# A change to a kernel

A Trainium2 kernel in Tile. Each change is traced through the code before it is run; then its result is given, and at the end why.

## The inputs

The reference program's inputs, by name, type and shape:

~~~text
x: float32 [4, 256, 64, 64]
L0_conv_smooth_w: float32 [256, 256, 3, 3]
L0_conv_smooth_b: float32 [256]
L0_conv_gn1_w: float32 [256]
L0_conv_gn1_b: float32 [256]
L0_conv_g_w: float32 [128, 256]
L0_conv_g_b: float32 [128]
L0_conv_theta_w: float32 [128, 256]
L0_conv_theta_b: float32 [128]
L0_conv_phi_w: float32 [128, 256]
L0_conv_phi_b: float32 [128]
L0_conv_w_w: float32 [256, 128]
L0_conv_w_b: float32 [256]
L0_conv_gn2_w: float32 [256]
L0_conv_gn2_b: float32 [256]
L1_conv_g_norm: float32 [1, 256, 1, 1]
L1_conv_w_qkv: float32 [384, 256]
L1_conv_w_out: float32 [256, 128]
L1_conv_b_out: float32 [256]
L1_conv_g_out: float32 [1, 256, 1, 1]
L2_conv_Wd1: float32 [8, 256]
L2_conv_bd1: float32 [8]
L2_conv_Wd2: float32 [2304, 8]
L2_conv_bd2: float32 [2304]
L2_conv_Wp1: float32 [8, 256]
L2_conv_bp1: float32 [8]
L2_conv_Wp2: float32 [65536, 8]
L2_conv_bp2: float32 [65536]
L2_conv_bias: float32 [256]
L3_conv_experts: float32 [4, 256, 256, 1, 1]
L3_conv_w1: float32 [64, 256]
L3_conv_w2: float32 [4, 64]
~~~

## The kernel

This version passes the check below. Parts that the changes do not touch are left out, as marked.

~~~python
from contextlib import ExitStack
import concourse.bass as bass
import concourse.tile as tile
from concourse import mybir
from concourse.masks import make_identity
from concourse._compat import with_exitstack
F32 = mybir.dt.float32
AF = mybir.ActivationFunctionType
ALU = mybir.AluOpType
AX = mybir.AxisListType
P = 128
NH = 2
HW = 64
N = HW * HW
CH = 1024
RB = 8
HEADS, HD = 4, 32
HID = HEADS * HD
R = 8
NE = 4
EH = 64
NQ = N // 512
GUARD_MAX, NORM2_MAX = (1e28, 1e25), 3600.0
# ... lines 24 to 37 stand in the diff
            for n in part:
                credit += n * self.rate
# ... lines 40 to 50 stand in the diff
    nc = tc.nc
    B = x.shape[0]
    cp = ctx.enter_context(tc.tile_pool(name="const", bufs=1))
    wk = ctx.enter_context(tc.tile_pool(name="work", bufs=1))
    sp = ctx.enter_context(tc.tile_pool(name="small", bufs=2))
    pp = ctx.enter_context(tc.tile_pool(name="ps", bufs=1, space=bass.MemoryType.PSUM))
    def k4(name):
        return wk.tile([P, CH], F32, tag="k4", name=name, bufs=10)
    pool4 = k4
    def k2(name):
        return wk.tile([P, 512], F32, tag="k2", name=name, bufs=6)
    def junk():
        return wk.tile([P, 512], F32, tag="junk", name="junk")
    def bank(name):
        return pp.tile([P, 512], F32, tag="bank", name=name, bufs=8)
    def tt(o, a, b, op):
        nc.vector.tensor_tensor(o, a, b, op)
    def stt(o, a, s, b, op0, op1):
        nc.vector.scalar_tensor_tensor(o, a, s, b, op0, op1)
    def add_by_dma(o, i):
        nc.gpsimd.dma_start(out=o, in_=i, accum_op=ALU.add)
    xp = cp.tile([P, NH, HW + 2, HW], F32, name="xp")
    big = cp.tile([P, NH, N], F32, name="big")
    tpg = cp.tile([P, 3, N], F32, name="tpg")
    ra = cp.tile([P, NH, IY, HW + 2], F32, name="ra")
# ... lines 76 to 82 stand in the diff
    nc.gpsimd.memset(ra[:, :, :, HW + 1:HW + 2], 0.0)
    def load_x(b):
        for h in range(NH):
            for q in range(2):
                rows = bass.ts(q, HW // 2)
                nc.sync.dma_start(out=xin[:, h, rows, :],
                                  in_=x[b, bass.ts(h, P), bass.ts(q, N // 2)].rearrange("p (y x) -> p y x", x=HW))
    load_x(0)
    def resident(name, src):
        t = cp.tile(list(src.shape), F32, name=name)
        nc.sync.dma_start(out=t, in_=src)
        return t
    bigf = big.rearrange("p h n -> p (h n)")
# ... lines 96 to 121 left out
    def block_average(name, k):
        member = sp.tile([P, P // k], F32, name=name + "_m", bufs=1)
# ... lines 124 to 136 left out
    ps = bank("ps_wn")
# ... lines 138 to 141 left out
    wmax = sp.tile([P, 1], F32, name="wmax", bufs=1)
    nc.vector.tensor_reduce(wmax, ps[:, 0:2 * HID], AX.X, ALU.max)
    for side in range(2):
        nc.vector.tensor_scalar(guard[:, side, B * NQ:B * NQ + 1], wmax, GUARD_MAX[side] / NORM2_MAX, None, ALU.mult)
    filters = tc.dram_tile([TY, NH, P, TX, NH, P], F32, name="filters")
    def transform_filter():
        taps = wc_s.rearrange("p h (i j) o -> p h i j o", i=3)
        across = bigf[:, NW:NW + 2 * NH * 3 * NH * P].rearrange("p (k h i o) -> p k h i o", k=2, h=NH, i=3)
        s = rt.rearrange("p h y x -> p (h y x)")[:, 0:NH * 3 * NH * P].rearrange("p (h i o) -> p h i o", h=NH, i=3)
        u = tpg.rearrange("p k n -> p (k n)").rearrange("p (a b h o) -> p a b h o", a=TY, b=TX, h=NH)
        for h in range(NH):
            tt(s[:, h], taps[:, h, :, 0], taps[:, h, :, 2], ALU.add)
            tt(across[:, 0, h], s[:, h], taps[:, h, :, 1], ALU.add)
            tt(across[:, 1, h], s[:, h], taps[:, h, :, 1], ALU.subtract)
        for b in range(TX):
            f = 0.5 if b in (1, 2) else 1.0
            w = [across[:, b - 1, :, i, :] if b in (1, 2) else taps[:, :, i, 0 if b == 0 else 2] for i in range(3)]
# ... lines 159 to 175 left out
    def stats_tile():
        return sp.tile([P, NH, 8, 6], F32, name="st")
    def group_finish(st, avg, eps, shift=None):
        mv = sp.tile([P, NH, 2], F32, name="mv")
        for h in range(NH):
            nc.vector.bn_aggr(mv[:, h, :], st[:, h, :, :].rearrange("p c s -> p (c s)"))
        if shift is not None:
            tt(mv[:, :, 0], mv[:, :, 0], shift, ALU.add)
        yield 1
        pm = bank("pm")
# ... lines 186 to 193 left out
        pv = bank("pv")
        nc.tensor.matmul(pv[:, 0:NH], avg, ev, start=True, stop=True)
        rstd = sp.tile([P, NH], F32, name="rstd")
# ... lines 197 to 199 left out
    def norm_bias(gm, rstd, shift):
        nb = sp.tile([P, NH], F32, name="nb")
        tt(nb, shift, gm, ALU.subtract)
        tt(nb, nb, rstd, ALU.mult)
        return nb
    def affine(gm, rstd, gw, gb, before, factor):
        sc = sp.tile([P, NH], F32, name="sc")
        sh = sp.tile([P, NH], F32, name="sh")
        tt(sc, rstd, gw, ALU.mult)
        tt(sh, before, gm, ALU.subtract)
        tt(sh, sh, sc, ALU.mult)
        tt(sh, sh, gb, ALU.add)
        if factor != 1.0:
            nc.vector.tensor_scalar(sc, sc, factor, None, ALU.mult)
            nc.vector.tensor_scalar(sh, sh, factor, None, ALU.mult)
        return sc, sh
    def negated(gm, rstd):
        nb = sp.tile([P, NH], F32, name="nb")
        stt(nb, gm, -1.0, rstd, ALU.mult, ALU.mult)
        return nb
    xs_d = tc.dram_tile([B, NH, P, N], F32, name="xs_d")
    wy_d = tc.dram_tile([B, NH, P, N], F32, name="wy_d")
    image = big.rearrange("p h (i k x) -> p h i k x", k=MY, x=HW)
    def rows_of(k, h=None):
        sel = slice(k, k + MY * (IY - 1) + 1, MY)
        return xp[:, :, sel, :] if h is None else xp[:, h, sel, :]
    def down(a):
        A, T = ra[:, :, :, 1:HW + 1], rt
        mul, add, sub = ALU.mult, ALU.add, ALU.subtract
# ... lines 229 to 239 left out
    def across(k):
        def col(j):
            return ra[:, :, :, j:j + MX * (IX - 1) + 1:MX]
        v = k4("v")
# ... lines 244 to 246 left out
    def convolve(w, b):
        st = stats_tile()
        for h in range(NH):
            for c in range(8):
                nc.vector.bn_stats(st[:, h, c, :], xin[:, h, bass.ts(c, RB), :].rearrange("p y x -> p (y x)"))
                yield 0.3
        _, gm, rstd = yield from group_finish(st, avg8, 1e-5)
        nb = negated(gm, rstd)
        for q in range(4):
            rows = bass.ts(q, HW // 4)
            nc.vector.tensor_scalar(xin[:, 0, rows, :], xin[:, 0, rows, :], gm[:, 0:1], rstd[:, 0:1],
                                    ALU.subtract, ALU.mult)
            nc.scalar.activation(xin[:, 1, rows, :], xin[:, 1, rows, :], AF.Identity,
                                 bias=nb[:, 1:2], scale=rstd[:, 1:2])
            yield 0.5
        st = stats_tile()
        def stats(k):
            for oh in range(NH):
                for s in range(2):
                    nc.vector.bn_stats(st[:, oh, 2 * k + s, :], image[:, oh, bass.ts(s, IY // 2), k, :])
        PRODUCTS = [(a, k) for a in range(TY) for k in (1, 2, 0, 3)]
        def load_filters(i):
            res = []
            for oh in range(NH):
                u = wk.tile([P, NH, P], F32, tag="u", name="u", bufs=4)
                nc.sync.dma_start(out=u, in_=filters[PRODUCTS[i][0], oh, :, PRODUCTS[i][1]])
                res.append(u)
            return res
        us = load_filters(0)
        for h in range(NH):
            nc.sync.dma_start(out=xs_d[b, h], in_=x[b, bass.ts(h, P), :])
        dst, one = [None] * NH, [None] * NH
        def products(a, k, v, u):
            ps = [bank("ps_conv") for _ in range(NH)]
            for oh in range(NH):
                for h in range(NH):
                    nc.tensor.matmul(ps[oh], u[oh][:, h, :], v[:, bass.ts(h, 512)], start=(h == 0), stop=(h == NH - 1))
                if k == 1:
                    one[oh] = k2("one").rearrange("p (y x) -> p y x", x=IX)
                    nc.scalar.copy(one[oh], ps[oh].rearrange("p (y x) -> p y x", x=IX))
            if k != 1:
                w.later(1, lambda: joined(a, k, ps))
        def joined(a, k, ps):
            for oh in range(NH):
                p = ps[oh].rearrange("p (y x) -> p y x", x=IX)
                if k == 2:
                    dst[oh] = image[:, oh, :, a, :] if a in (0, 1, 3) else k4("t").rearrange("p (y x) -> p y x", x=HW)
                even, odd = dst[oh][:, :, 0::2], dst[oh][:, :, 1::2]
# ... lines 295 to 297 left out
                elif k == 0:
# ... lines 299 to 301 left out
            if k == 3:
                for oh in range(NH):
                    w.later(1, lambda oh=oh, t=dst[oh]: rows_joined(a, oh, t))
                if a == 4:
                    for j in range(3):
                        w.later(2 + j, lambda j=j: stats(j))
        def rows_joined(a, oh, t):
            y0, y1, y2, y3 = (image[:, oh, :, j, :] for j in range(MY))
            if a == 2:
                tt(y2, y1, t, ALU.add)
                tt(y1, y1, t, ALU.subtract)
                tt(y0, y0, y2, ALU.add)
            elif a == 4:
                both = k4("both").rearrange("p (y x) -> p y x", x=HW)
                tt(both, y3, t, ALU.add)
                tt(y3, y3, t, ALU.subtract)
                tt(y0, y0, both, ALU.add)
# ... lines 319 to 321 left out
            elif a == 5:
                tt(y3, y3, t, ALU.add)
        for i, (a, k) in enumerate(PRODUCTS):
# ... lines 325 to 331 left out
            w.later(1, lambda a=a, k=k, v=v, u=u: products(a, k, v, u))
            yield 0.9
        yield from w.pending()
        stats(3)
        bias = vec_s[:, V_SB, :]
        _, gm, rstd = yield from group_finish(st, avg32, 1e-5, bias)
        sc, sh = affine(gm, rstd, vec_s[:, V_G1W, :], vec_s[:, V_G1B, :], bias, 1.0)
        for c in range(N // CH):
            cols = bass.ts(c, CH)
            for h in range(NH):
                nc.scalar.activation(big[:, h, cols], big[:, h, cols], AF.Relu, bias=sh[:, h:h + 1], scale=sc[:, h:h + 1])
                w.later(1, lambda h=h, cols=cols: add_by_dma(xs_d[b, h, :, cols], big[:, h, cols]))
                yield 0.3
    def project():
        for c in range(N // 512):
            cols = bass.ts(c, 512)
            for k in (1, 0):
                ps = bank("ps_tp")
                for h in range(NH):
                    nc.tensor.matmul(ps, wtpg_s[:, h, k, :], big[:, h, cols], start=(h == 0), stop=(h == NH - 1))
                nc.scalar.activation(tpg[:, k, cols], ps, AF.Identity, bias=btp_s[:, k:k + 1])
            ps = bank("ps_g").rearrange("p (j o) -> p j o", o=P)
            for j in range(4):
                for h in range(NH):
                    nc.tensor.matmul(ps[:, j, :], big[:, h, bass.ts(4 * c + j, P)], wtpg_s[:, h, 2, :],
# ... lines 357 to 359 left out
    NM = N // CH * 4
    wy_stats = {}
    def attend(b):
        probs, todo = {}, []
        st = wy_stats[b] = sp.tile([P, NH, 8, 6], F32, name="wy_st")
        def logits(i):
            q, m = divmod(i, NM)
            pr = k4("pr")
            for s in range(2):
                pf = bank("pf")
# ... lines 370 to 372 left out
        def ended(q, py, tot):
            at = b * NQ + q
            inv = wk.tile([P, 512], F32, tag="inv", name="inv")
            nc.vector.scalar_tensor_tensor(inv, tot[:, 0:512], 1.0, tot[:, 512:CH], ALU.mult, ALU.add,
                                           accum_out=guard[:, 0, at:at + 1])
            yield
            pss = bank("pss")
# ... lines 380 to 385 left out
            nc.scalar.activation(junk(), inv, AF.Copy, accum_out=guard[:, 1, at:at + 1])
            wt = k4("wt").rearrange("p (h n) -> p h n", h=NH)
            for h in range(NH):
                ps = bank("ps_wy")
                nc.tensor.matmul(ps, ww_s[:, bass.ts(h, P)], yt, start=True, stop=True)
                nc.scalar.copy(wt[:, h, :], ps)
            yield
            for h in range(NH):
                nc.vector.bn_stats(st[:, h, q, :], wt[:, h, :])
            nc.sync.dma_start(out=wy_d[b].rearrange("h p n -> p h n")[:, :, bass.ts(q, 512)], in_=wt)
        logits(0)
        for i in range(NQ * NM):
            q, m = divmod(i, NM)
            if m == 0:
                py = bank("py")
                tot = k4("tot")
# ... lines 402 to 405 left out
                                 start=(m == 0 and s == 0), stop=(m == NM - 1 and s == 1))
            if m == 1:
                tt(tot, probs[i - 1], probs[i], ALU.add)
            elif m > 1:
                tt(tot, tot, probs[i], ALU.add)
            for t in todo:
                next(t, None)
            if m == NM - 1:
                todo = [ended(q, py, tot)]
                next(todo[0])
            yield i + 1 < NQ * NM
# ... lines 417 to 447 stand in the diff
        NC = N // 512
        def normed(c):
            cols = bass.ts(c, 512)
            xg = k4("xg").rearrange("p (h n) -> p h n", h=NH)
            for h in range(NH):
                nc.scalar.activation(xg[:, h, :], big[:, h, cols], AF.Identity, bias=nb[:, h:h + 1], scale=rstd[:, h:h + 1])
            sq = k4("sq").rearrange("p (h n) -> p h n", h=NH)
            nc.scalar.activation(sq, xg, AF.Square)
            s2 = k2("s2")
            tt(s2, sq[:, 0, :], sq[:, 1, :], ALU.add)
            return xg, s2
        def norms(s2):
            ps = bank("ps_ss")
            for j in range(4):
                nc.tensor.matmul(ps[:, j:j + 1], s2[:, bass.ts(j, P)], ones[:, 0:1], start=True, stop=True)
            rinv = sp.tile([P, 4], F32, name="rinv", bufs=4)
# ... lines 464 to 466 left out
        def qkv(xg, rinv):
            qk = k4("qk").rearrange("p (j o) -> p j o", j=4)
            v1 = k4("v1")[:, 0:4 * (P + 1)].rearrange("p (j o) -> p j o", j=4)
            nc.gpsimd.memset(v1[:, :, P:P + 1], 1.0)
            for j in range(4):
                ps = bank("ps_qkv")
# ... lines 473 to 475 left out
                nc.scalar.activation(qk[:, j, :], ps[:, 0:2 * HID], AF.Exp, scale=rinv[:, j:j + 1])
                nc.scalar.activation(v1[:, j, 0:P], ps[:, 2 * HID:3 * HID], AF.Copy, scale=rinv[:, j:j + 1])
                yield 0.125
            q = qk[:, :, 0:HID].rearrange("p j (g d) -> p j g d", d=HD)
            qs = sp.tile([P, 4, HEADS], F32, name="qs", bufs=3)
# ... lines 481 to 484 left out
        def context(c, qk, v1):
            pt = bank("ps_qt")
            for j in range(4):
                nc.tensor.transpose(pt[:, bass.ts(j, P)], qk[:, j, 0:HID], ident)
            nc.scalar.copy(qT[:, bass.ts(c, 512)], pt)
# ... lines 490 to 492 left out
        ahead = normed(0)
        yield 1
        ready = ahead[0], norms(ahead[1])
        last = None
        for c in range(NC):
            if c + 1 < NC:
                ahead = normed(c + 1)
            yield 0.5
            if last is not None:
                context(c - 1, *last)
            last = yield from qkv(*ready)
            if c + 1 < NC:
                ready = ahead[0], norms(ahead[1])
        yield 1
        context(NC - 1, *last)
# ... lines 508 to 512 left out
        pt = bank("ps_cm")
        nc.tensor.transpose(pt[:, 0:P], cm, ident)
        cmT = k2("cmT")[:, 0:P]
        nc.scalar.copy(cmT, pt[:, 0:P])
        yield 1
        pw = bank("ps_w2")
# ... lines 519 to 522 left out
        st = stats_tile()
        def outputs(c):
            zr = sp.tile([P, 4], F32, name="zr", bufs=3)
            banks = []
            for s in range(2):
                ps = bank("ps_o").rearrange("p (j o) -> p j o", j=2)
                for j in range(2):
                    nc.tensor.matmul(ps[:, j, :], qT[:, bass.ts(4 * c + 2 * s + j, P)], w2, start=True, stop=True)
                for j in range(2):
                    nc.scalar.activation(junk()[:, 0:NH * P], ps[:, j, :], AF.Square, accum_out=zr[:, 2 * s + j:2 * s + j + 1])
                banks.append(ps)
            nc.vector.tensor_scalar(zr, zr, 1e-24, None, ALU.max)
            rsqrt(zr, zr)
            return zr, banks
# ... lines 537 to 542 stand in the diff
            cols = bass.ts(c, 512)
            for h in range(NH):
                pt = bank("ps_zt")
                for j in range(4):
                    nc.tensor.transpose(pt[:, bass.ts(j, P)], z[:, j, bass.ts(h, P)], ident)
                stt(big[:, h, cols], pt, gains[:, 1, h:h + 1], big[:, h, cols], ALU.mult, ALU.add)
                nc.vector.bn_stats(st[:, h, c, :], big[:, h, cols])
        last = None
        for c in range(NC):
            zb = outputs(c)
            yield 0.6
            if last is not None:
                added(c - 1, last)
            last = scaled(*zb)
            yield 0.6
        yield 1
        added(NC - 1, last)
        return st
    TAPS = [(i, j) for i in range(3) for j in range(3) if (i, j) != (1, 1)]
    def generated(w, b, big, k4, st, sh, diag):
        _, gm, rstd = yield from group_finish(st, avg8, 1e-5, sh)
        nb = norm_bias(gm, rstd, sh)
        off = sp.tile([P, NH], F32, name="off")
        tt(off, gm, sh, ALU.subtract)
# ... lines 567 to 569 left out
        pb1 = bank("ps_b1")
        for h in range(NH):
            nc.tensor.matmul(pb1[0:2 * R, 0:1], w1n[:, h, :], off[:, h:h + 1], start=(h == 0), stop=(h == NH - 1))
        b1n = sp.tile([2 * R, 1], F32, name="b1n")
        tt(b1n, b1_s, pb1[0:2 * R, 0:1], ALU.subtract)
        hs = sp.tile([2 * R, 8], F32, name="hs")
        pk = k2("pk")
        nc.sync.dma_start(out=pk, in_=bp2)
        def load_wp2(j):
            t = pool4("wp2").rearrange("p (r o) -> p r o", r=2)
            nc.sync.dma_start(out=t, in_=wp2[:, bass.ts(j, 2), :])
            return t
        for c in range(N // 512):
            ps = bank("ps_h")
            for h in range(NH):
                nc.tensor.matmul(ps[0:2 * R, :], w1n[:, h, :], big[:, h, bass.ts(c, 512)],
# ... lines 586 to 593 stand in the diff
        pd = sp.tile([2 * R, 2 * R], F32, name="pd")
        nc.vector.tensor_scalar(pd, ident[0:2 * R, 0:2 * R], pooled, 1.0 / N, ALU.mult, ALU.mult)
        yield 1
        ppl = bank("ps_pool")
        nc.tensor.matmul(ppl[:, 0:2 * R], ones[0:2 * R, :], pd, start=True, stop=True)
        pb = sp.tile([P, 2 * R], F32, name="pb")
        nc.vector.tensor_copy(pb, ppl[:, 0:2 * R])
        dkp = k2("dkp")[:, 0:NH * 9 * R].rearrange("p (k r) -> p k r", r=R)
        tt(dkp, wd2_s, pb[:, 0:R].unsqueeze(1).to_broadcast([P, NH * 9, R]), ALU.mult)
        dk = sp.tile([P, NH * 9], F32, name="dk")
        nc.vector.tensor_reduce(dk, dkp, AX.X, ALU.add)
        tt(dk, dk, bd2_s, ALU.add)
        st = stats_tile()
        rows = CH // HW
        PARTS = [(c, h) for c in range(N // CH) for h in range(NH)]
        def centre(i):
            c, h = PARTS[i]
            t = k4("dw")
            k = h * 9 + 4
            nc.scalar.activation(t.rearrange("p (y x) -> p y x", x=HW), xin[:, h, bass.ts(c, rows), :], AF.Copy, scale=dk[:, k:k + 1])
            return t
        def pointwise(c, s, dw):
            res = []
            for oh in range(NH):
                ps = bank("ps_pw")
                for h in range(NH):
                    nc.tensor.matmul(ps, pk[:, h * NH * P + oh * P:h * NH * P + (oh + 1) * P], dw[h][:, bass.ts(s, 512)],
                                     start=(h == 0), stop=(h == NH - 1))
                res.append(ps)
            w.later(1, lambda: pointwise_added(2 * c + s, res))
        def pointwise_added(c, res):
            cols = bass.ts(c, 512)
            for oh in range(NH):
                tt(big[:, oh, cols], res[oh], big[:, oh, cols], ALU.add)
                nc.vector.bn_stats(st[:, oh, c, :], big[:, oh, cols])
        def taps(i):
            c, h = PARTS[i]
            dst = dw[i].rearrange("p (y x) -> p y x", x=HW)
            for ty, tx in TAPS:
                dx = tx - 1
                x0, x1 = max(0, -dx), min(HW, HW - dx)
                k = h * 9 + 3 * ty + tx
# ... lines 636 to 655 stand in the diff
        dw = {mine[0]: centre(mine[0])}
        slices = [load_wp2(0), load_wp2(1)]
# ... lines 658 to 666 stand in the diff
                    if j % 2 == 1 and j // 2 + 2 < R // 2:
                        slices.append(load_wp2(j // 2 + 2))
# ... lines 669 to 674 stand in the diff
        yield 2
        yield from w.pending()
# ... lines 677 to 687 stand in the diff
        pool = sp.tile([P, NH], F32, name="rpool")
        tt(pool, mv[:, :, 0], gm, ALU.subtract)
        tt(pool, pool, rstd, ALU.mult)
        yield 1
        ph = bank("ps_hid")
        for h in range(NH):
            nc.tensor.matmul(ph[0:EH, 0:1], rw1_s[:, h, :], pool[:, h:h + 1], start=(h == 0), stop=(h == NH - 1))
        hid = sp.tile([EH, 1], F32, name="hid")
        nc.vector.tensor_scalar(hid, ph[0:EH, 0:1], 0.0, None, ALU.max)
        hb = k2("hb")[0:EH, 0:P]
        nc.vector.tensor_scalar(hb, ones[0:EH, :], hid, None, ALU.mult)
        yield 1
        pl = bank("ps_log")
        nc.tensor.matmul(pl[:, 0:NE], hb, rw2_s, start=True, stop=True)
        nm = sp.tile([P, 1], F32, name="lnm")
        nc.vector.tensor_reduce(nm, pl[:, 0:NE], AX.X, ALU.max, negate=True)
        al = sp.tile([P, NE], F32, name="al")
        asum = sp.tile([P, 1], F32, name="asum")
        nc.scalar.activation(al, pl[:, 0:NE], AF.Exp, bias=nm, accum_out=asum)
        nc.vector.reciprocal(asum, asum)
        nc.vector.tensor_scalar(al, al, asum, None, ALU.mult)
        wm = k2("wm")
        for j in range(NE):
            if j == 0:
                nc.vector.tensor_scalar(wm, ex[j // 2][:, j % 2, :], al[:, 0:1], None, ALU.mult)
# ... lines 713 to 747 stand in the diff
            for part in parts:
                yield from part(w)
# ... lines 750 to 755 stand in the diff
        count = iter(range(1 << 20))
        def take(name):
            i = next(count)
            return pool(name) if i % 2 else spare[i // 2 % len(spare)]
        return take
    transform_filter()
    run(Chain(lambda w: convolve(w, 0)).steps())
    run(project())
    E = mybir.EngineType
    with tc.manual_schedule(engines={E.PE, E.Activation, E.DVE, E.Pool, E.SP}):
        for b in range(B - 1):
            attention = attend(b)
# ... lines 768 to 784 stand in the diff
    nc = tc.nc
    B = x.shape[0]
    cp = ctx.enter_context(tc.tile_pool(name="const", bufs=1))
    slots = ctx.enter_context(tc.tile_pool(name="slots", bufs=9))
    tp = ctx.enter_context(tc.tile_pool(name="trans", bufs=2))
    sp = ctx.enter_context(tc.tile_pool(name="small", bufs=3))
    psf = ctx.enter_context(tc.tile_pool(name="psf", bufs=2, space=bass.MemoryType.PSUM))
    pst = ctx.enter_context(tc.tile_pool(name="pst", bufs=2, space=bass.MemoryType.PSUM))
    psa = ctx.enter_context(tc.tile_pool(name="psa", bufs=2, space=bass.MemoryType.PSUM))
    def slot(name):
        return slots.tile([P, N], F32, tag="slot", name=name)
    def wide(name):
        return psf.tile([P, CH], F32, tag="wide", name=name)
    def bank(name):
        return pst.tile([P, 512], F32, tag="bank", name=name)
    def acc(name):
        return psa.tile([P, 512], F32, tag="acc", name=name)
    def load_x(b):
        halves = []
        for h in range(NH):
            t = slot(f"x_{b}_{h}")
            for q in range(2):
                cols = bass.ts(q, N // 2)
                nc.sync.dma_start(out=t[:, cols], in_=x[b, h * P:(h + 1) * P, cols])
            halves.append(t)
# ... lines 810 to 853 left out
    def group_stats(src, avg, eps):
        st = sp.tile([P, NH, 8, 6], F32, name="st")
        mv = sp.tile([P, NH, 2], F32, name="mv")
        for h in range(NH):
            for c in range(8):
                nc.vector.bn_stats(st[:, h, c, :], src[h][:, bass.ts(c, 512)])
            nc.vector.bn_aggr(mv[:, h, :], st[:, h, :, :].rearrange("p c s -> p (c s)"))
# ... lines 861 to 870 left out
        rstd = sp.tile([P, NH], F32, name="rstd")
# ... lines 872 to 875 left out
    def affine(gm, rstd, gw, gb, factor):
        sc = sp.tile([P, NH], F32, name="sc")
        sh = sp.tile([P, NH], F32, name="sh")
        nc.vector.tensor_tensor(sc, rstd, gw, ALU.mult)
        nc.vector.tensor_tensor(sh, gm, sc, ALU.mult)
        nc.vector.tensor_tensor(sh, gb, sh, ALU.subtract)
        if factor != 1.0:
            nc.vector.tensor_scalar(sc, sc, factor, None, ALU.mult)
            nc.vector.tensor_scalar(sh, sh, factor, None, ALU.mult)
        return sc, sh
    def normalised(src, gm, rstd, name):
        res = []
        for h in range(NH):
            t = slot(f"{name}_{h}")
            for q in range(2):
                cols = bass.ts(q, N // 2)
                nc.vector.tensor_scalar(t[:, cols], src[h][:, cols], gm[:, h:h + 1], rstd[:, h:h + 1],
                                        ALU.subtract, ALU.mult)
            res.append(t)
        return res
    TAPS = [(1, 1)] + [(i, j) for i in range(3) for j in range(3) if (i, j) != (1, 1)]
    def window(dy, dx, row0, rows):
        y0, y1 = max(row0, -dy), min(row0 + rows, HW - dy)
        x0, x1 = max(0, -dx), min(HW, HW - dx)
        return (slice(y0 - row0, y1 - row0), slice(x0, x1)), (slice(y0 + dy, y1 + dy), slice(x0 + dx, x1 + dx))
    def image(t):
        return t.rearrange("p (y x) -> p y x", x=HW)
    def attention(b, theta, phi, g):
        NJ = N // CH
        for grp in range(N // 256):
            pT = [slot(f"pT_{b}_{grp}_{k}").rearrange("p (m n) -> p m n", n=256) for k in range(2)]
            for half in range(2):
                i = 2 * grp + half
                pr = slot(f"p_{b}_{i}")
                nm = sp.tile([P, NJ], F32, name="nm", bufs=6)
                es = sp.tile([P, NJ], F32, name="es", bufs=6)
                for j in range(NJ):
# ... lines 913 to 917 left out
                    nc.scalar.activation(pr[:, bass.ts(j, CH)], ps, AF.Exp, bias=nm[:, j:j + 1],
                                         accum_out=es[:, j:j + 1])
                nM = sp.tile([P, 1], F32, name="nM", bufs=6)
                nc.vector.tensor_reduce(nM, nm, AX.X, ALU.min)
                w = sp.tile([P, NJ], F32, name="w", bufs=6)
                nc.scalar.activation(w, nm, AF.Exp, bias=nM, scale=-1.0)
                nc.vector.tensor_tensor(es, es, w, ALU.mult)
                tot = sp.tile([P, 1], F32, name="tot", bufs=6)
# ... lines 926 to 928 left out
                for j in range(NJ):
                    cols = bass.ts(j, CH)
                    nc.vector.tensor_scalar(pr[:, cols], pr[:, cols], w[:, j:j + 1], None, ALU.mult)
                    for s in range(2):
                        q = 2 * j + s
                        pt = bank("ps_pt")
                        for k in range(4):
                            nc.tensor.transpose(pt[:, bass.ts(k, P)], pr[:, bass.ts(4 * q + k, P)], ident)
                        dst = pT[q // 4][:, 4 * (q % 4):4 * (q % 4) + 4, bass.ts(half, P)]
                        src = pt.rearrange("p (k n) -> p k n", n=P)
                        if s == 0:
                            nc.vector.tensor_copy(dst, src)
                        else:
                            nc.scalar.copy(dst, src)
            py = acc("ps_y")
            for m in range(N // P):
                nc.tensor.matmul(py[:, 0:256], g[:, bass.ts(m, P)], pT[m // 16][:, m % 16, :],
                                 start=(m == 0), stop=(m == N // P - 1))
            nc.vector.tensor_copy(theta[:, bass.ts(grp, 256)], py[:, 0:256])
    def layer0(b, r):
        _, gm, rstd = group_stats(r, avg8, 1e-5)
        xn = normalised(r, gm, rstd, f"xn0_{b}")
        xs = []
        for oh in range(NH):
            t = slot(f"xs_{b}_{oh}")
            for c in range(N // CH):
                ps = wide("ps_conv")
                for s in range(2):
                    row0 = (2 * c + s) * RB
                    dst = image(ps[:, bass.ts(s, 512)])
                    k = 0
                    for ty, tx in TAPS:
                        (oy, ox), (iy, ix) = window(ty - 1, tx - 1, row0, RB)
                        for h in range(NH):
                            nc.tensor.matmul(dst[:, oy, ox], wc_s[:, h, 3 * ty + tx, bass.ts(oh, P)],
                                             image(xn[h])[:, iy, ix], start=(k == 0), stop=(k == 17))
                            k += 1
                nc.scalar.activation(t[:, bass.ts(c, CH)], ps, AF.Identity, bias=vec_s[:, V_SB, oh:oh + 1])
            xs.append(t)
        _, gm, rstd = group_stats(xs, avg32, 1e-5)
        sc, sh = affine(gm, rstd, vec_s[:, V_G1W, :], vec_s[:, V_G1B, :], 1.0)
        for c in range(N // CH):
            for h in range(NH):
                cols = bass.ts(c, CH)
                nc.scalar.activation(xs[h][:, cols], xs[h][:, cols], AF.Relu,
                                     bias=sh[:, h:h + 1], scale=sc[:, h:h + 1])
        theta, phi, g = slot(f"theta_{b}"), slot(f"phi_{b}"), slot(f"g_{b}")
        for c in range(N // CH):
            for k, dst in ((0, theta), (1, phi)):
                ps = wide("ps_tp")
                for s in range(2):
                    for h in range(NH):
                        nc.tensor.matmul(ps[:, bass.ts(s, 512)], wtpg_s[:, h, k, :],
                                         xs[h][:, bass.ts(2 * c + s, 512)], start=(h == 0), stop=(h == NH - 1))
                if k == 0:
                    nc.scalar.activation(dst[:, bass.ts(c, CH)], ps, AF.Identity, bias=btp_s[:, 0:1])
                else:
                    nc.vector.tensor_scalar(dst[:, bass.ts(c, CH)], ps, btp_s[:, 1:2], None, ALU.add)
            ps = wide("ps_g")
            for j in range(CH // P):
                for h in range(NH):
                    nc.tensor.matmul(ps[:, bass.ts(j, P)], xs[h][:, bass.ts(c * (CH // P) + j, P)],
                                     wtpg_s[:, h, 2, :], start=(h == 0), stop=(h == NH - 1))
            nc.vector.tensor_tensor(g[:, bass.ts(c, CH)].rearrange("p (j o) -> p j o", o=P),
                                    ps.rearrange("p (j o) -> p j o", o=P),
                                    bg_s.unsqueeze(1).to_broadcast([P, CH // P, P]), ALU.add)
        for h in range(NH):
            for c in range(N // CH):
                cols = bass.ts(c, CH)
                nc.gpsimd.tensor_tensor(r[h][:, cols], r[h][:, cols], xs[h][:, cols], ALU.add)
        attention(b, theta, phi, g)
        wy = []
        for oh in range(NH):
            t = slot(f"wy_{b}_{oh}")
            for c in range(N // CH):
# ... lines 1004 to 1007 left out
                nc.scalar.activation(t[:, bass.ts(c, CH)], ps, AF.Identity, bias=vec_s[:, V_WB, oh:oh + 1])
            wy.append(t)
        _, gm, rstd = group_stats(wy, avg32, 1e-5)
        sc, sh = affine(gm, rstd, vec_s[:, V_G2W, :], vec_s[:, V_G2B, :], 0.1)
        for h in range(NH):
            for c in range(N // CH):
                cols = bass.ts(c, CH)
                nc.scalar.activation(wy[h][:, cols], wy[h][:, cols], AF.Identity,
                                     bias=sh[:, h:h + 1], scale=sc[:, h:h + 1])
                nc.vector.tensor_tensor(r[h][:, cols], r[h][:, cols], wy[h][:, cols], ALU.add)
    def layer1(b, r):
        NB = N // P
        _, gm, rstd = group_stats(r, avg8, 1e-5)
        xg = normalised(r, gm, rstd, f"xg_{b}")
        pss = acc("ps_ss")
        for c in range(N // 512):
# ... lines 1024 to 1035 left out
        for j2 in range(NB // 2):
# ... lines 1037 to 1042 left out
            for o, dst in ((0, q), (1, k)):
                nc.vector.tensor_tensor(dst[:, bass.ts(j2, 2 * HID)].rearrange("p (s o) -> p s o", s=2),
                                        ps[:, :, bass.ts(o, HID)], rb, ALU.mult)
            for s in range(2):
                j = 2 * j2 + s
                nc.scalar.activation(v[:, bass.ts(j, HID)], ps[:, s, bass.ts(2, HID)], AF.Copy,
                                     scale=rinv[:, j:j + 1])
        qT = slot(f"qT_{b}")
        G = 8
        for c in range(NB // G):
# ... lines 1053 to 1062 left out
            for s in range(2):
                pt = bank("ps_qt")
                for i in range(4):
                    nc.tensor.transpose(pt[:, bass.ts(i, P)], q[:, bass.ts(c * G + 4 * s + i, P)], ident)
                nc.scalar.copy(qT[:, bass.ts(2 * c + s, 512)], pt)
        km = sp.tile([P, P], F32, name="km", bufs=1)
        nc.vector.tensor_reduce(km, k.rearrange("p (j d) -> p d j", d=HID), AX.X, ALU.max)
        pk = bank("ps_km")
# ... lines 1071 to 1073 left out
        kd = sp.tile([P, P], F32, name="kd", bufs=1)
        nc.vector.tensor_scalar(kd, ident, kmax, None, ALU.mult)
        pkb = bank("ps_kb")
        nc.tensor.matmul(pkb[:, 0:P], ones, kd, start=True, stop=True)
        kmb = sp.tile([P, P], F32, name="kmb", bufs=1)
        nc.vector.tensor_copy(kmb, pkb[:, 0:P])
        for c in range(4):
            kc = k[:, bass.ts(c, CH)]
# ... lines 1082 to 1091 left out
        cm = sp.tile([P, P], F32, name="cm", bufs=1)
# ... lines 1093 to 1097 left out
        w2 = sp.tile([P, NH * P], F32, name="w2", bufs=1)
        nc.vector.tensor_scalar(w2, pw[:, 0:NH * P], rk, float(HD) ** -0.5, ALU.mult, ALU.mult)
        for c in range(NB // 4):
            ps = wide("ps_o").rearrange("p (j o) -> p j o", j=4)
            for j in range(4):
                nc.tensor.matmul(ps[:, j, :], qT[:, bass.ts(4 * c + j, P)], w2, start=True, stop=True)
            z = tp.tile([P, 4, NH * P], F32, tag="t4k", name="z")
            nc.vector.tensor_tensor(z, ps, bo_s.unsqueeze(1).to_broadcast([P, 4, NH * P]), ALU.add)
            zr = sp.tile([P, 4], F32, name="zr")
            for j in range(4):
                junk = tp.tile([P, NH * P], F32, tag="junk", name="junk")
                nc.scalar.activation(junk, z[:, j, :], AF.Square, accum_out=zr[:, j:j + 1])
            nc.vector.tensor_scalar(zr, zr, 1e-24, None, ALU.max)
            nc.scalar.activation(zr, zr, AF.Sqrt)
            nc.vector.reciprocal(zr, zr)
            nc.vector.tensor_tensor(z, z, zr.unsqueeze(2).to_broadcast([P, 4, NH * P]), ALU.mult)
# ... lines 1114 to 1120 left out
    def layer2(b, r):
        wp2_s = slot(f"wp2_{b}").rearrange("p (r o) -> p r o", r=R)
        nc.sync.dma_start(out=wp2_s, in_=wp2)
        _, gm, rstd = group_stats(r, avg8, 1e-5)
# ... lines 1125 to 1147 left out
        dw = [slot(f"dw_{b}_{h}") for h in range(NH)]
        for part in range(2):
            rows = HW // 2
            for h in range(NH):
                dst = image(dw[h][:, bass.ts(part, N // 2)])
# ... lines 1153 to 1177 left out
    def layer3(b, r):
        ex = slot(f"ex_{b}")[:, 0:NE * NH * NH * P].rearrange("p (k o) -> p k o", k=NE)
        nc.sync.dma_start(out=ex, in_=experts)
        mv, gm, rstd = group_stats(r, avg8, 1e-5)
# ... lines 1182 to 1200 left out
        wm = tp.tile([P, NH, NH * P], F32, tag="t2k", name="wm")
# ... lines 1202 to 1216 left out
    for b in range(B):
# ... lines 1218 to 1220 left out
        ahead = load_x(b + 1) if b + 1 < B else None
# ... lines 1222 to 1224 left out
def conv_preact_kernel(ctx: ExitStack, tc: tile.TileContext, *args):
    nc = tc.nc
    B = args[0].shape[0]
# ... lines 1228 to 1238 left out
    with tc.tile_pool(name="guard_ps", bufs=1, space=bass.MemoryType.PSUM) as gps:
# ... lines 1240 to 1245 left out
def _laid_out(i):
# ... lines 1247 to 1251 left out
    tpg = np.stack([i["L0_conv_theta_w"], i["L0_conv_phi_w"], i["L0_conv_g_w"]])
# ... lines 1253 to 1276 left out
def kernel(**inputs):
# ... lines 1278 to 1284 left out
    for name, a in _laid_out({k: _np.asarray(v) for k, v in inputs.items()}).items():
        a = _np.ascontiguousarray(a)
        arrays[f"in_{name}_dram"] = a
        args.append(nc.dram_tensor(f"in_{name}_dram", a.shape, _mybir.dt.from_np(a.dtype), kind="ExternalInput").ap())
    shape = inputs["x"].shape
    args.append(nc.dram_tensor("out_0_dram", (shape[0], NH * P, N), _mybir.dt.float32, kind="ExternalOutput").ap())
    with _tile.TileContext(nc) as tc:
        conv_preact_kernel(tc, *args)
    res = _run(nc, [arrays], core_ids=[0])
    return _np.asarray(res.results[0]["out_0_dram"]).reshape(shape)
~~~

## The check

Each version is built for the chip and then run in the instruction-level simulator with its race detector on. The run must end, and the outputs must be finite and agree with the reference within bounds. A version can fail by a data race, a semaphore race, a deadlock, NaN or inf, wrong values, a read of memory that it has not written, or a refusal by the build. The simulator fills memory that was never written with NaN and refuses most reads of bytes that still belong to an earlier tile. Tile gives a tile its slot at its first write; tiles of one tag take their slots in the order in which the code first writes them, while other ready work may be reordered; a deadlock over slots is found when the kernel is built. The race detector takes semaphore waits and drains, with what follows from them, as order. Queue order serves between TensorE's matmuls and transposes, except in the row-tile case below; on another engine it does not order a compute instruction's write after an earlier compute instruction's read, whatever the distance. It also counts as data races, when nothing orders them, two engines on one PSUM bank and 32-partition quadrant, reads included; two matmuls from different row tiles of one tiling mode into one bank and quadrant; and two Pool instructions in which different Q7 cores both read or both write the same 16 partitions, the cores being counted from each operand's start partition. A wait on an engine's compute instruction covers its earlier compute instructions. Most reads of SBUF or PSUM bytes last written under another tensor's name are refused, padding included.

## Change 1, to the kernel above

~~~diff
--- before.py
+++ after.py
@@ -24,14 +24,31 @@
 V_SB, V_G1W, V_G1B, V_WB, V_G2W, V_G2B, V_GN, V_GO, V_L2B = range(9)
 TY, MY, TX, MX = 6, 4, 4, 2
 IY, IX = HW // MY, HW // MX
+CNT=[0]; N_B=[0]
+def list_count(g):
+    for k in g:
+        N_B[0]+=1
+        yield k
 class Chain:
-    def __init__(self, layers, rate=1.0):
+    def __init__(self, layers, rate=1.0, held=()):
         self.layers, self.rate, self.due = layers(self), rate, []
+        self.held, self.room = held, 0
+    def fill(self):
+        if self.room > 0 and self.held:
+            self.room -= 1
+            self.later(1, self.held.pop(0)())
     def later(self, n, f):
         self.due.append((n, f))
     def pending(self):
         while self.due:
             yield 1
+    def tick(self):
+        due = [(k - 1, f) for k, f in self.due]
+        self.due = [d for d in due if d[0] > 0]
+        for k, f in due:
+            if k <= 0:
+                f()
+        self.fill()
     def steps(self):
         credit = 0.0
         for part in (self.layers, self.pending()):
@@ -40,11 +57,7 @@
                 while credit >= 1:
                     credit -= 1
                     yield
-                    due = [(k - 1, f) for k, f in self.due]
-                    self.due = [d for d in due if d[0] > 0]
-                    for k, f in due:
-                        if k <= 0:
-                            f()
+                    self.tick()
 @with_exitstack
 def conv_preact_fast(ctx: ExitStack, tc: tile.TileContext, guard, x, wc, wtpg, ww, wqkv, wout, w1cat, wd2,
                      bd2, wp2, bp2, experts, rw1, rw2, vec, btp, bg, bo, b1cat, out):
@@ -76,7 +89,8 @@
     rt = cp.tile([P, NH, IY, HW], F32, name="rt")
     theta, phi, g = tpg[:, 0, :], tpg[:, 1, :], tpg[:, 2, :]
     xin = xp[:, :, 1:HW + 1, :]
-    qT = xp.rearrange("p h y x -> p h (y x)")[:, 0, HW:HW + N]
+    x_cols = xp.rearrange("p h y x -> p h (y x)")[:, :, HW:HW + N]
+    qT = x_cols[:, 0, :]
     nc.gpsimd.memset(xp[:, :, 0, :], 0.0)
     nc.gpsimd.memset(xp[:, :, HW + 1, :], 0.0)
     nc.gpsimd.memset(ra[:, :, :, 0:1], 0.0)
@@ -417,31 +431,39 @@
         for t in todo:
             for _ in t:
                 yield
-    def nonlocal_out(w, b, big, k4):
+    def nonlocal_out(w, b, big, k4, xs_in):
         PARTS = [(c, h) for c in range(N // CH) for h in range(NH)]
         def load_parts(i):
             c, h = PARTS[i]
-            wy, xs = k4("wy"), k4("xs")
+            wy = k4("wy")
             nc.sync.dma_start(out=wy, in_=wy_d[b, h, :, bass.ts(c, CH)])
+            if xs_in is not None:
+                return wy, xs_in[:, h, bass.ts(c, CH)]
+            xs = k4("xs")
             nc.sync.dma_start(out=xs, in_=xs_d[b, h, :, bass.ts(c, CH)])
             return wy, xs
-        parts = [load_parts(0), load_parts(1)]
+        ahead = 2 if xs_in is None else 6
+        parts = [load_parts(i) for i in range(ahead)]
+        if xs_in is not None:
+            yield 1
+        w.room += 2
         bias = vec_s[:, V_WB, :]
         _, gm, rstd = yield from group_finish(wy_stats[b], avg32, 1e-5, bias)
         sc, sh = affine(gm, rstd, vec_s[:, V_G2W, :], vec_s[:, V_G2B, :], bias, 0.1)
         st = stats_tile()
         for i, (c, h) in enumerate(PARTS):
             cols = bass.ts(c, CH)
-            if i + 2 < len(PARTS):
-                parts.append(load_parts(i + 2))
             wy, xs = parts[i]
             stt(big[:, h, cols], wy, sc[:, h:h + 1], xs, ALU.mult, ALU.add)
+            if i + ahead < len(PARTS):
+                parts.append(load_parts(i + ahead))
             yield 0.6
             for s in range(2):
                 nc.vector.bn_stats(st[:, h, 2 * c + s, :], big[:, h, bass.ts(2 * c + s, 512)])
             yield 0.6
         return st, sh
-    def linear_attention(w, b, big, qT, k4, st, sh):
+    def linear_attention(w, b, big, qT, k4, st, sh, alone):
+        w.room += 2
         _, gm, rstd = yield from group_finish(st, avg8, 1e-5, sh)
         nb = norm_bias(gm, rstd, sh)
         pctx = bank("ps_ctx")
@@ -537,6 +559,10 @@
         def scaled(zr, banks):
             z = k4("z").rearrange("p (j o) -> p j o", j=4)
             for s in range(2):
+                if alone and s == 0:
+                    for j in range(2):
+                        nc.scalar.activation(z[:, j, :], banks[0][:, j, :], AF.Copy, scale=zr[:, j:j + 1])
+                    continue
                 tt(z[:, bass.ts(s, 2), :], banks[s], zr[:, bass.ts(s, 2)].unsqueeze(2).to_broadcast([P, 2, NH * P]), ALU.mult)
             return z
         def added(c, z):
@@ -586,8 +612,11 @@
                                  start=(h == 0), stop=(h == NH - 1))
             nc.scalar.activation(junk()[0:2 * R, :], ps[0:2 * R, :], AF.Relu, bias=b1n, accum_out=hs[:, c:c + 1])
             h, q = c % 2, c // 2
-            nc.scalar.activation(xin[:, h, bass.ts(q, CH // HW), :], big[:, h, bass.ts(q, CH)].rearrange("p (y x) -> p y x", x=HW),
-                                 AF.Identity, bias=nb[:, h:h + 1], scale=rstd[:, h:h + 1])
+            normed = xin[:, h, bass.ts(q, CH // HW), :], big[:, h, bass.ts(q, CH)].rearrange("p (y x) -> p y x", x=HW)
+            if diag is not None and h == 1:
+                nc.vector.tensor_scalar(*normed, rstd[:, h:h + 1], nb[:, h:h + 1], ALU.mult, ALU.add)
+            else:
+                nc.scalar.activation(*normed, AF.Identity, bias=nb[:, h:h + 1], scale=rstd[:, h:h + 1])
             yield 0.5
         pooled = sp.tile([2 * R, 1], F32, name="pooled")
         nc.vector.tensor_reduce(pooled, hs, AX.X, ALU.add)
@@ -636,20 +665,25 @@
                 stt(dst[:, :, x0:x1], xp[:, h, c * rows + ty:c * rows + ty + rows, x0 + dx:x1 + dx], dk[:, k:k + 1],
                     dst[:, :, x0:x1], ALU.mult, ALU.add)
                 yield 0.62
-        def taps_by_products(i):
-            c, h = PARTS[i]
-            dw[i] = k4("dw")
-            for s in range(2):
-                ps = bank("ps_dw")
-                dst = ps.rearrange("p (y x) -> p y x", x=HW)
-                for n, (ty, tx) in enumerate([(1, 1)] + TAPS):
-                    dx = tx - 1
-                    x0, x1 = max(0, -dx), min(HW, HW - dx)
-                    y0 = (2 * c + s) * RB + ty
-                    nc.tensor.matmul(dst[:, :, x0:x1], diag[:, 3 * ty + tx, :], xp[:, h, y0:y0 + RB, x0 + dx:x1 + dx],
-                                     start=(n == 0), stop=(n == 8))
-                nc.scalar.copy(dw[i][:, bass.ts(s, 512)], ps)
+        def taps_by_products(parts):
+            for i in parts:
+                c, h = PARTS[i]
+                dw[i] = k4("dw")
+                for s in range(2):
+                    ps = bank("ps_dw")
+                    dst = ps.rearrange("p (y x) -> p y x", x=HW)
+                    for n, (ty, tx) in enumerate([(1, 1)] + TAPS):
+                        dx = tx - 1
+                        x0, x1 = max(0, -dx), min(HW, HW - dx)
+                        y0 = (2 * c + s) * RB + ty
+                        nc.tensor.matmul(dst[:, :, x0:x1], diag[:, 3 * ty + tx, :], xp[:, h, y0:y0 + RB, x0 + dx:x1 + dx],
+                                         start=(n == 0), stop=(n == 8))
+                        if n == 8:
+                            nc.scalar.copy(dw[i][:, bass.ts(s, 512)], ps)
+                        yield
         mine = [i for i, (c, h) in enumerate(PARTS) if diag is None or h == 0 or c == 0]
+        others = [i for i in range(len(PARTS)) if i not in mine]
+        products, credit = taps_by_products(others), 0.0
         if diag is not None:
             for k in range(9):
                 nc.scalar.activation(diag[:, k, :], ident, AF.Copy, scale=dk[:, 9 + k:10 + k])
@@ -658,9 +692,12 @@
         for n, i in enumerate(mine):
             if n + 1 < len(mine):
                 dw[mine[n + 1]] = centre(mine[n + 1])
-            if diag is not None and i + 3 not in mine and i % 2 == 0 and i + 3 < len(PARTS):
-                taps_by_products(i + 3)
-            yield from taps(i)
+            for wait in taps(i):
+                credit += 18 * len(others) / (8 * (len(mine) - 1))
+                while credit >= 1:
+                    credit -= 1
+                    next(products, None)
+                yield wait
             if n == 0:
                 for j in range(R):
                     stt(pk, slices[j // 2][:, j % 2, :], pb[:, R + j:R + j + 1], pk, ALU.mult, ALU.add)
@@ -669,6 +706,9 @@
                     yield 0.35
             c, h = PARTS[i]
             if h == NH - 1 or i + 1 not in mine:
+                if n == len(mine) - 1:
+                    for _ in products:
+                        pass
                 d = [dw[2 * c + h] for h in range(NH)]
                 for s in range(2):
                     w.later(1 + s, lambda c=c, s=s, d=d: pointwise(c, s, d))
@@ -677,11 +717,12 @@
         sh2 = sp.tile([P, NH], F32, name="sh2")
         tt(sh2, sh, vec_s[:, V_L2B, :], ALU.add)
         return st, sh2
-    def mixed(w, b, big, k4, st, sh):
+    def mixed(w, b, big, k4, st, sh, held):
         ex = []
         for j in range(NE // 2):
             ex.append(pool4("ex").rearrange("p (k o) -> p k o", k=2))
             nc.sync.dma_start(out=ex[j], in_=experts[:, bass.ts(j, 2), :])
+        w.room += 7
         mv, gm, rstd = yield from group_finish(st, avg8, 1e-5, sh)
         off = sp.tile([P, NH], F32, name="off")
         tt(off, gm, sh, ALU.subtract)
@@ -713,35 +754,49 @@
             else:
                 stt(wm, ex[j // 2][:, j % 2, :], al[:, j:j + 1], wm, ALU.mult, ALU.add)
             yield 0.5
-        wm = wm.rearrange("p (h o) -> p h o", h=NH)
+        mix = wm.rearrange("p (h o) -> p h o", h=NH)
+        wm = []
         for h in range(NH):
-            nc.vector.tensor_scalar(wm[:, h, :], wm[:, h, :], rstd[:, h:h + 1], None, ALU.mult)
+            wm.append(mix[:, h, :] if held is None else wk.tile([P, NH * P], F32, tag="u", name="wmh", bufs=4))
+            nc.vector.tensor_scalar(wm[h], mix[:, h, :], rstd[:, h:h + 1], None, ALU.mult)
         yield 1
         pb3 = bank("ps_b3")
         for oh in range(NH):
             for h in range(NH):
-                nc.tensor.matmul(pb3[:, oh:oh + 1], wm[:, h, bass.ts(oh, P)], off[:, h:h + 1],
+                nc.tensor.matmul(pb3[:, oh:oh + 1], wm[h][:, bass.ts(oh, P)], off[:, h:h + 1],
                                  start=(h == 0), stop=(h == NH - 1))
         b3 = sp.tile([P, NH], F32, name="b3")
         tt(b3, sh, pb3[:, 0:NH], ALU.subtract)
-        for c in range(N // 512):
+        def product(c, oh):
             cols = bass.ts(c, 512)
-            for oh in range(NH):
-                ps = bank("ps_ex")
-                for h in range(NH):
-                    nc.tensor.matmul(ps, wm[:, h, bass.ts(oh, P)], big[:, h, cols], start=(h == 0), stop=(h == NH - 1))
+            ps = bank("ps_ex")
+            for h in range(NH):
+                nc.tensor.matmul(ps, wm[h][:, bass.ts(oh, P)], big[:, h, cols], start=(h == 0), stop=(h == NH - 1))
+            def added():
                 res = k2("res")
                 stt(res, ps, b3[:, oh:oh + 1], big[:, oh, cols], ALU.add, ALU.add)
-                w.later(1, lambda oh=oh, cols=cols, res=res: nc.sync.dma_start(out=out[b, bass.ts(oh, P), cols], in_=res))
-                yield 0.1
-    def tail(b, big, qT, k4=k4, diag=None):
+                return lambda: nc.sync.dma_start(out=out[b, bass.ts(oh, P), cols], in_=res)
+            return added
+        for c in range(N // 512):
+            for oh in range(NH):
+                if held is not None:
+                    held.append(lambda c=c, oh=oh: lambda added=product(c, oh): added()())
+                else:
+                    w.later(1, product(c, oh)())
+                    yield 0.1
+    def tail(b, big, qT, k4=k4, diag=None, xs_in=None, held=None):
         def layers(w):
-            st, sh = yield from nonlocal_out(w, b, big, k4)
-            st = yield from linear_attention(w, b, big, qT, k4, st, sh)
+            st, sh = yield from nonlocal_out(w, b, big, k4, xs_in)
+            st = yield from linear_attention(w, b, big, qT, k4, st, sh, diag is not None)
             st, sh = yield from generated(w, b, big, k4, st, sh, diag)
             if b + 2 < B:
                 load_x(b + 2)
-            yield from mixed(w, b, big, k4, st, sh)
+            elif b + 2 == B:
+                for h in range(NH):
+                    for q in range(2):
+                        half_image = bass.ts(q, N // 2)
+                        nc.sync.dma_start(out=x_cols[:, h, half_image], in_=xs_d[b + 1, h, :, half_image])
+            yield from mixed(w, b, big, k4, st, sh, held)
         return layers
     def both(*parts):
         def layers(w):
@@ -750,6 +805,7 @@
         return layers
     def run(*steps):
         for _ in steps[0]:
+            CNT[0] += 1
             for s in steps[1:]:
                 next(s, None)
     def in_turns(spare, pool):
@@ -768,17 +824,29 @@
             parts = [tail(b - 1, big, qT)] if b > 0 else []
             if b == 0:
                 load_x(1)
+            CNT[0]=0
             run(Chain(both(*parts, lambda w: convolve(w, b + 1)), 1.5 if b == 0 else 0.86).steps(), attention)
+            print('steps', b, CNT[0])
             while next(attention, False):
                 pass
             run(project(), attention)
-        attention, before = attend(B - 1), Chain(tail(B - 2, big, qT), 3.4).steps()
-        run(attention, before)
+        held = []
         spare = [t.rearrange("p h y x -> p h (y x)")[:, h, 0:CH] for t in (ra, rt) for h in range(NH)]
         diag = tpg[:, NH, 0:9 * P].rearrange("p (k q) -> p k q", k=9)
-        last = Chain(tail(B - 1, tpg[:, 0:NH, :], tpg[:, NH, :], in_turns(spare, k4), diag)).steps()
-        run(last, before, before, before, before)
-        run(before)
+        attention = attend(B - 1)
+        CNT[0]=0
+        run(Chain(tail(B - 2, big, qT, held=held), 2.0).steps(), attention)
+        end = Chain(tail(B - 1, tpg[:, 0:NH, :], tpg[:, NH, :], in_turns(spare, k4), diag, x_cols), held=held)
+        last = end.steps()
+        while next(attention, False):
+            pass
+        print('steps last', CNT[0], len(held)); next(last); CNT[0]=0
+        for room, _ in zip((2, 0, 2, 1), attention):
+            end.room += room
+            end.tick()
+            if room == 2:
+                end.fill()
+        run(last); print('last steps', CNT[0], len(held))
 @with_exitstack
 def conv_preact_general(ctx: ExitStack, tc: tile.TileContext, x, wc, wtpg, ww, wqkv, wout, w1cat, wd2,
                        bd2, wp2, bp2, experts, rw1, rw2, vec, btp, bg, bo, b1cat, out):
~~~

### Trace

1. The diff, hunk by hunk.
- `Chain`: gains `held`, `room`, `fill`, `tick`. `CNT` and the prints only count.
- `x_cols`: a [128, 2, 4096] view of the inner rows of `xp`. `qT` keeps its bytes.
- `nonlocal_out`: optional `xs_in`, 6 `wy` loads ahead, loads moved behind the `stt`, `room += 2`. Tag `k4`, `spare`, `wy_d`.
- `linear_attention`: `room += 2`; `scaled` reads `banks[0]` on ScalarE when `alone`.
- `generated`: half 1 of `xin` normalised on VectorE when `diag` is set; `taps_by_products` becomes a generator paced by `credit` and drained at the last part. Tags `bank`, `k4`.
- `mixed`: `room += 7`; `wm` goes to tag `u` when `held` is given; the 16 products are queued in `held`. Tags `bank`, `k2`, tensor `out`.
- `tail`: for `b + 2 == B`, DMA of `xs_d[b + 1]` into `x_cols`.
- Driver: tail B-2 leads at rate 2.0 with `attention` following; then `zip((2, 0, 2, 1), attention)`; then `run(last)`.

2. The budget for `held`. `mixed` of image B-2 appends 8 × 2 = 16 entries. An entry runs only through `fill`: `if self.room > 0 and self.held: self.room -= 1`. Each entry holds the only matmuls, `stt` and DMA for `out[B-2, oh, cols]`. The room of `end` comes from 2 + 2 + 7 = 11 in the layers and 2 + 0 + 2 + 1 = 5 in the `zip` loop. The sum is 16 only if that loop makes all four trips. The `room` increments during tail B-2 go to another `Chain` object and are lost to `end`.

3. How far does `attention` get before the `zip`? `run` calls `next(s, None)` once per step of the leading chain. `attend` yields once per `i`, NQ × NM = 8 × 16 = 128 times, and then once per remaining yield of `ended`. The printed yields of tail B-2 (`diag` None, `held` given) give a lower bound:
- `nonlocal_out`: 1 + 8 × 1.2 = 10.6.
- `linear_attention`: 1 + 1 + 8 × (0.5 + 4 × 0.125) + 1 + 1 + 8 × 1.2 + 1 = 22.6.
- `generated`: 1 + 8 × 0.5 + 1 + 8 × 8 × 0.62 + 8 × 0.35 + 2 = 50.5.
- `mixed`: 1 + 1 + 1 + 4 × 0.5 + 1 = 6.

The total is 89.7, and at rate 2.0 that is at least 179 steps.

4. Does that count agree with the constants of the passing code? `convolve` prints 4.8 + 1 + 2 + 24 × 0.9 + 1 + 2.4 = 32.8. With the tail and its 1.6 for the products, (91.3 + 32.8) × 0.86 ≈ 107 steps, somewhat under the 128 of `attend`, and the following `while next(attention, False)` finishes the rest. The scale is consistent.

5. The `zip` loop by hand. Step 128 of `run` receives the `False`. `ended` has one more printed yield and at most six in lines 380 to 385, which are left out; lines 402 to 405 are left out too and end inside a matmul call. With 51 steps to spare, `attention` is exhausted inside `run`. `while next(attention, False)` ends at once. `zip` takes 2, meets `StopIteration`, and the body never runs. `end.room` gains nothing there. On the other side, `ended(7)` has run in full, so `wy_stats[B-1]` and `wy_d[B-1]` are complete before the last tail reads them.

6. What follows. `end` pops at most 11 entries: indices 0 to 10, the first (c 0, oh 0), a middle one (c 2, oh 1), the last (c 5, oh 0). Entries 11 to 15 stay in the list: (5, 1), (6, 0), (6, 1), (7, 0), (7, 1). `pending` watches `self.due` alone and does not drain `held`. So `out[B-2, 128:256, 2560:4096]` and `out[B-2, 0:128, 3072:4096]` receive no DMA from `conv_preact_fast`. No printed instruction reads `out`, so no refused read stops the run. Lines 1228 to 1245, which decide on the general kernel, are left out. On the printed lines those bytes keep the NaN fill of unwritten memory.

7. The entries that do run. `self.held.pop(0)()` evaluates the default `added=product(c, oh)`, which issues two matmuls into a fresh bank with `start=(h == 0)`. One tick later `added()()` issues the `stt` and the store. Is `big` still intact? The last tail works in `tpg[:, 0:NH, :]`, so nothing rewrites it. `b3` has two slots for two live tiles. The two `wmh` tiles are 1024 bytes per partition, the size of `u`, and take two of four slots after the last `load_filters`. One extra bank is live per tick.

8. `x_cols`. The DMA is traced after `generated` of image B-2, whose taps are the last readers of `xp`; Tile adds the write-after-read waits. `xs_d[B-1]` was filled and accumulated in `convolve(B-1)`, earlier in program order. All 2 × 2 pieces of 2048 columns are loaded, and the pad rows 0 and 65 lie outside `HW:HW + N`. The last `nonlocal_out` reads them before `generated` rewrites `xin`, all under the name `xp`.

9. Six loads ahead. `in_turns` hands out spare 0, pool, spare 1, pool, spare 2, pool, then spare 3 and pool for parts 6 and 7. No spare repeats among the eight. The layer now takes 8 tiles instead of 16, the same phase modulo 8, so the later rotation is unchanged.

10. Paced products. `mine` = [0, 1, 2, 4, 6], `others` = [3, 5, 7], credit 54 / 32 = 1.6875 per tap, 13.5 per part. The counts after n = 0 to 3 are 13, 27, 40, 54. `dw[3]` is complete at 18 and needed after n = 2; `dw[5]` at 36, needed after n = 3; `dw[7]` at 54, and the drain covers n = 4. The generator is lazy, so its first matmul comes after the nine `diag` writes. The order of takes is dw 0, 1, 3, 2, 5, 4, 7, 6: eight consecutive takes, four distinct spares.

11. New operands. The ScalarE copy reads `banks[0]` with an fp32 pointer scale, behind its own `Square` reads; VectorE reads `banks[1]`, a different live tile and hence a different bank. The VectorE `tensor_scalar` has two fp32 pointer scalars and computes x · rstd + nb, which equals the replaced activation. SBUF does not grow.

12. Weighing. Steps 7 to 11 close without a race, a slot cycle or an illegal operand. The shortfall of steps 5 and 6 arises at trace time and is the same on every schedule: five blocks of `out[B-2]` are never stored. The build and the run should end, and the output should show NaN there; finite wrong values would be the result only if the output buffer started out filled.

Verdict before the run: it produces NaN or inf (chance of passing: 3 in 100).

### Result

The version produced NaN or inf.

~~~text
output 0 (4, 256, 64, 64): relative error nan (under 2e-2 is asked for); farthest at (2, 0, 48, 0): nan for -0.4631584584712982; 327680 of 4194304 elements are not finite
~~~

## Trying a fix

Steps 5 and 6 found it: `zip` makes no trip, so five entries stay in `held`. Five blocks of 128 × 512 are the 327680 elements, and (2, 0, 48, 0) is image B-2, column 3072. The repair must grant those five rooms whether or not `attention` is exhausted.

~~~diff
--- before.py
+++ after.py
@@ -842,5 +842,6 @@
             pass
         print('steps last', CNT[0], len(held)); next(last); CNT[0]=0
-        for room, _ in zip((2, 0, 2, 1), attention):
+        for room in (2, 0, 2, 1):
+            next(attention, None)
             end.room += room
             end.tick()
~~~

The loop now always makes four trips and grants 5 rooms, which with 2 + 2 + 7 covers all 16 entries; `pending` keeps ticking while `fill` refills `due`. At most two extra `bank` and `k2` tiles are live there, after attention's last readers. The pops in the last tail's layers keep their places among its tiles. The remaining risk is a slot cycle, or finite wrong values that the NaN hid. Chance of passing: 90 in 100.

The patched version passed the check.

The run passed, which confirms that with the five rooms granted all 16 entries run, and that the NaN hid no second fault that the check catches; the patched version was not run on a chip. The patch cures the fault, adds no order and gives up no part of the change. It does not restore the overlap with `attention`, already exhausted there. `pending` still ignores `held`, so another shortfall would again drop stores silently. No hunk was tested alone.

## Why change 1 failed

An entry of `held` runs only when a call of `fill` finds room, so the rooms granted while the code is traced must reach the length of the list. Five of those rooms were tied to a second generator's remaining yields, which rate 2.0 had used up. In the kernel before the change every product was issued inside the loop of `mixed`, and `pending` drained the stores queued in `due`.

A chip would be harmed too: `conv_preact_fast` issues no store for those blocks, so unless the general kernel rewrites them they keep whatever the buffer held.

The trace in hindsight. Steps 5 and 6 decided it, and both hold.

Steps 3 to 5 rested in part on left-out lines: the sums 89.7 and 32.8 count printed yields only, and the bound on the yields of `ended` came from the length of the omitted part. Exactly five missing blocks fit a `zip` with no trip. Step 6 left open whether the general kernel rewrites `out`, and step 12 whether the buffer starts filled; the NaN shows neither happened in this run. Steps 7 to 11 named no second fault, and the pass of the patched version agrees.

To carry over. When stores are moved into a deferred list that is emptied by credits, add up the credits actually granted at trace time, including those in a loop over a generator that may already be exhausted. Check that the sum reaches the length of the list, or that a final loop drains it.
